# Regrouping of the Vector engine's one-hot builds and window adds in the edge-summing loop

A Trainium2 kernel in raw Bass, reviewed for correctness before it was run.

## The reference

~~~python
import numpy as np
import jax
import jax.numpy as jnp
def _softmax(x, axis=-1):
    return jax.nn.softmax(x, axis=axis)
def _gelu(x):
    return jax.nn.gelu(x, approximate=True)
def _silu(x):
    return jax.nn.silu(x)
def _sigmoid(x):
    return jax.nn.sigmoid(x)
def _layernorm(x, axis=-1, eps=1e-05):
    m = jnp.mean(x, axis=axis, keepdims=True)
    v = jnp.var(x, axis=axis, keepdims=True)
    return (x - m) / jnp.sqrt(v + eps)
def _scatter_add(tgt, idx, src, axis=0):
    return tgt.at[idx].add(src)
def _segment_sum(src, seg, n):
    return jax.ops.segment_sum(src, seg, n)
kernel_name = 'mk_gps_d1_gnn_r8_4dfa1a'
def setup_inputs(seed: int=0):
    np.random.seed(seed)
    _w = jnp.asarray
    def _rec_inputs():
        import jax
        import jax.numpy as jnp
        _gk = jax.random.key(seed)
        x = -0.000125 + 0.9999 * jax.random.normal(jax.random.fold_in(_gk, 1), (8192, 512), jnp.float32)
        src = jax.random.randint(jax.random.fold_in(_gk, 2), (131072,), 0, 8192, jnp.int32)
        dst = jax.random.randint(jax.random.fold_in(_gk, 3), (131072,), 0, 8192, jnp.int32)
        _o = jnp.argsort(dst, stable=True)
        src = src[_o]
        dst = dst[_o]
        edge_weight = jax.random.uniform(jax.random.fold_in(_gk, 12), (131072,), jnp.float32, 0.0, 0.999998)
        return (x, src, dst, edge_weight)
    x, src, dst, edge_weight = _rec_inputs()
    def _L0_gnn_setup():
        import jax, jax.numpy as jnp
        import numpy as np
        N_NODES = 8192
        N_EDGES = 65536
        FEAT_DIM = 512
        EMBED_DIM = 512
        key = jax.random.key(seed)
        k1, k2, k3, k4, k5 = jax.random.split(key, 5)
        x = jax.random.normal(k1, (N_NODES, FEAT_DIM), dtype=jnp.float32)
        limit = float(np.sqrt(6.0 / (EMBED_DIM + FEAT_DIM)))
        weight = jax.random.uniform(k2, (EMBED_DIM, FEAT_DIM), dtype=jnp.float32, minval=-limit, maxval=limit)
        row = jax.random.randint(k3, (N_EDGES,), 0, N_NODES, dtype=jnp.int64)
        col = jax.random.randint(k4, (N_EDGES,), 0, N_NODES, dtype=jnp.int64)
        vals = jax.random.uniform(k5, (N_EDGES,), dtype=jnp.float32)
        return {'x': x, 'weight': weight, 'row': row, 'col': col, 'vals': vals}
    _L0_gnn_all = _L0_gnn_setup()
    _L0_gnn_in = {k: v for k, v in _L0_gnn_all.items() if k in ('weight',)}
    del _L0_gnn_all
    def _L0_mix_setup():
        import jax, jax.numpy as jnp
        import numpy as np
        DIM = 512
        DIM_HEAD = 64
        HEADS = 8
        SCALE = 8.0
        DIM_INNER = DIM_HEAD * HEADS
        def _l2norm(t, axis=-1, eps=1e-12):
            return t / jnp.maximum(jnp.linalg.norm(t, axis=axis, keepdims=True), eps)
        key = jax.random.key(seed)
        k1, k2, k3, k4 = jax.random.split(key, 4)
        b, n = (8, 512)
        x = jax.random.normal(k1, (b, n, DIM), dtype=jnp.float32)
        gamma = jnp.ones((DIM,), dtype=jnp.float32)
        w_qkv = jax.random.normal(k2, (DIM, 3 * DIM_INNER), dtype=jnp.float32) * DIM ** (-0.5)
        temperature = jnp.ones((HEADS, 1, 1), dtype=jnp.float32)
        w_out = jax.random.normal(k3, (DIM_INNER, DIM), dtype=jnp.float32) * DIM_INNER ** (-0.5)
        return {'x': x, 'gamma': gamma, 'w_qkv': w_qkv, 'temperature': temperature, 'w_out': w_out}
    _L0_mix_all = _L0_mix_setup()
    _L0_mix_in = {k: v for k, v in _L0_mix_all.items() if k in ('gamma', 'w_qkv', 'temperature', 'w_out')}
    del _L0_mix_all
    def _L0_ffn_setup():
        import jax, jax.numpy as jnp
        import numpy as np
        CAPACITY_FACTOR = 1.25
        TOP_K = 2
        def _moe(x, Wg, W1, b1, W2, b2):
            B, T, D = x.shape
            N = Wg.shape[1]
            K = TOP_K
            BT = B * T
            BTK = BT * K
            C = int(np.ceil(CAPACITY_FACTOR * BTK / N))
            x_flat = x.reshape(BT, D)
            probs = jax.nn.softmax(x_flat @ Wg, axis=-1)
            vals, idx = jax.lax.top_k(probs, K)
            vals = vals / jnp.clip(vals.sum(-1, keepdims=True), 1e-09)
            a = idx.reshape(BTK)
            oh = jax.nn.one_hot(a, N, dtype=jnp.int32)
            rank = jnp.cumsum(oh, axis=0) - oh
            pos = jnp.take_along_axis(rank, a[:, None], axis=1)[:, 0]
            keep = pos < C
            dest = jnp.where(keep, a * C + pos, N * C)
            token = jnp.arange(BTK) // K
            buf = jnp.zeros((N * C, D), x.dtype).at[dest].set(x_flat[token], mode='drop')
            buf = buf.reshape(N, C, D)
            h = jax.nn.relu(jnp.einsum('ncd,ndh->nch', buf, W1) + b1[:, None, :])
            o = (jnp.einsum('nch,nhd->ncd', h, W2) + b2[:, None, :]).reshape(N * C, D)
            gathered = o[jnp.minimum(dest, N * C - 1)]
            w = vals.reshape(BTK) * keep.astype(x.dtype)
            y_flat = jax.ops.segment_sum(gathered * w[:, None], token, num_segments=BT)
            contrib = jax.ops.segment_sum(w, token, num_segments=BT)
            y_flat = jnp.where(contrib[:, None] <= 1e-12, x_flat, y_flat)
            return y_flat.reshape(B, T, D)
        key = jax.random.key(seed)
        ks = jax.random.split(key, 4)
        B, T, D, H, N = (8, 1024, 512, 512, 32)
        x = jax.random.normal(ks[0], (B, T, D), jnp.float32)
        Wg = jax.random.normal(ks[1], (D, N), jnp.float32) * 0.02
        W1 = jax.random.normal(ks[2], (N, D, H), jnp.float32) * 0.02
        b1 = jnp.zeros((N, H), jnp.float32)
        W2 = jax.random.normal(ks[3], (N, H, D), jnp.float32) * 0.02
        b2 = jnp.zeros((N, D), jnp.float32)
        return {'x': x, 'Wg': Wg, 'W1': W1, 'b1': b1, 'W2': W2, 'b2': b2}
    _L0_ffn_all = _L0_ffn_setup()
    _L0_ffn_in = {k: v for k, v in _L0_ffn_all.items() if k in ('Wg', 'W1', 'b1', 'W2', 'b2')}
    del _L0_ffn_all
    return {'x': x, 'src': src, 'dst': dst, 'edge_weight': edge_weight, 'L0_gnn_weight': _L0_gnn_in['weight'], 'L0_mix_gamma': _L0_mix_in['gamma'], 'L0_mix_w_qkv': _L0_mix_in['w_qkv'], 'L0_mix_temperature': _L0_mix_in['temperature'], 'L0_mix_w_out': _L0_mix_in['w_out'], 'L0_ffn_Wg': _L0_ffn_in['Wg'], 'L0_ffn_W1': _L0_ffn_in['W1'], 'L0_ffn_b1': _L0_ffn_in['b1'], 'L0_ffn_W2': _L0_ffn_in['W2'], 'L0_ffn_b2': _L0_ffn_in['b2']}
def reference(x, src, dst, edge_weight, L0_gnn_weight, L0_mix_gamma, L0_mix_w_qkv, L0_mix_temperature, L0_mix_w_out, L0_ffn_Wg, L0_ffn_W1, L0_ffn_b1, L0_ffn_W2, L0_ffn_b2):
    import jax
    import jax.numpy as jnp
    def _L0_gnn_ref(x, weight, row, col, vals):
        import jax, jax.numpy as jnp
        import numpy as np
        N_NODES = 8192
        N_EDGES = 65536
        FEAT_DIM = 512
        EMBED_DIM = 512
        h = jnp.einsum('nf,ef->ne', x, weight)
        msgs = vals[:, None] * h[col]
        out = jax.ops.segment_sum(msgs, row, num_segments=N_NODES)
        return out
    def _L0_mix_ref(x, gamma, w_qkv, temperature, w_out):
        import jax, jax.numpy as jnp
        import numpy as np
        DIM = 512
        DIM_HEAD = 64
        HEADS = 8
        SCALE = 8.0
        DIM_INNER = DIM_HEAD * HEADS
        def _l2norm(t, axis=-1, eps=1e-12):
            return t / jnp.maximum(jnp.linalg.norm(t, axis=axis, keepdims=True), eps)
        b, n, _ = x.shape
        xn = _l2norm(x) * DIM ** 0.5 * gamma
        qkv = xn @ w_qkv
        qkv = qkv.reshape(b, n, 3, HEADS, DIM_HEAD)
        qkv = jnp.transpose(qkv, (2, 0, 3, 4, 1))
        q, k, v = (qkv[0], qkv[1], qkv[2])
        q = _l2norm(q)
        k = _l2norm(k)
        q = q * jnp.exp(temperature)
        sim = jnp.einsum('bhdn,bhen->bhde', q, k) * SCALE
        attn = jax.nn.softmax(sim, axis=-1)
        out = jnp.einsum('bhde,bhen->bhdn', attn, v)
        out = jnp.transpose(out, (0, 3, 1, 2)).reshape(b, n, DIM_INNER)
        return out @ w_out
    def _L0_ffn_ref(x, Wg, W1, b1, W2, b2):
        import jax, jax.numpy as jnp
        import numpy as np
        CAPACITY_FACTOR = 1.25
        TOP_K = 2
        def _moe(x, Wg, W1, b1, W2, b2):
            B, T, D = x.shape
            N = Wg.shape[1]
            K = TOP_K
            BT = B * T
            BTK = BT * K
            C = int(np.ceil(CAPACITY_FACTOR * BTK / N))
            x_flat = x.reshape(BT, D)
            probs = jax.nn.softmax(x_flat @ Wg, axis=-1)
            vals, idx = jax.lax.top_k(probs, K)
            vals = vals / jnp.clip(vals.sum(-1, keepdims=True), 1e-09)
            a = idx.reshape(BTK)
            oh = jax.nn.one_hot(a, N, dtype=jnp.int32)
            rank = jnp.cumsum(oh, axis=0) - oh
            pos = jnp.take_along_axis(rank, a[:, None], axis=1)[:, 0]
            keep = pos < C
            dest = jnp.where(keep, a * C + pos, N * C)
            token = jnp.arange(BTK) // K
            buf = jnp.zeros((N * C, D), x.dtype).at[dest].set(x_flat[token], mode='drop')
            buf = buf.reshape(N, C, D)
            h = jax.nn.relu(jnp.einsum('ncd,ndh->nch', buf, W1) + b1[:, None, :])
            o = (jnp.einsum('nch,nhd->ncd', h, W2) + b2[:, None, :]).reshape(N * C, D)
            gathered = o[jnp.minimum(dest, N * C - 1)]
            w = vals.reshape(BTK) * keep.astype(x.dtype)
            y_flat = jax.ops.segment_sum(gathered * w[:, None], token, num_segments=BT)
            contrib = jax.ops.segment_sum(w, token, num_segments=BT)
            y_flat = jnp.where(contrib[:, None] <= 1e-12, x_flat, y_flat)
            return y_flat.reshape(B, T, D)
        return _moe(x, Wg, W1, b1, W2, b2)
    xn = _layernorm(x, axis=-1)
    x = x + _L0_gnn_ref(xn, L0_gnn_weight, src, dst, edge_weight) + _L0_mix_ref(xn[None], L0_mix_gamma, L0_mix_w_qkv, L0_mix_temperature, L0_mix_w_out)[0]
    x = x + _L0_ffn_ref(_layernorm(x, axis=-1)[None], L0_ffn_Wg, L0_ffn_W1, L0_ffn_b1, L0_ffn_W2, L0_ffn_b2)[0]
    return x
_drawn_inputs = setup_inputs
def setup_inputs(seed=0):
    import zlib
    import numpy as np
    out = dict(_drawn_inputs(seed))
    spreads = {'L0_mix_gamma': (1.0, 0.2),
     'L0_mix_temperature': (1.0, 0.2),
     'L0_ffn_b1': (0.0, 0.8),
     'L0_ffn_b2': (0.0, 0.292)}
    factors = {}
    for name, (base, spread) in spreads.items():
        noise = np.random.default_rng([zlib.crc32(name.encode()), seed]).standard_normal(out[name].shape)
        drawn = base * np.exp(spread * noise) if base else spread * noise
        out[name] = jnp.asarray(drawn.astype(out[name].dtype))
    for name, factor in factors.items():
        out[name] = (out[name] * factor).astype(out[name].dtype)
    return out
~~~

## The kernel before

This version passed the check below.

Parts that the change does not touch are left out, as marked.

~~~python
import concourse.bass as bass
from concourse import mybir
from contextlib import ExitStack
import math
P = 128
BANK = 512
D = 512
DC = D // P
class Chain:
    def __init__(self, eng, sem, passed=None):
        self.eng, self.sem, self.base, self.k, self.i, self.per = eng, sem, 0, 0, 0, 0
        self.passed = passed
    def at(self):
        return self.i * self.per + (self.base + self.k)
    def __call__(self, ins):
        ins.then_inc(self.sem, 1)
        self.k += 1
        self.eng.wait_ge(self.sem, self.at())
        if self.passed is not None and not isinstance(self.at(), int):
            self.eng.sem_inc(self.passed, 1)
    def round(self, i, per):
        if isinstance(i, int) and i == 0:
# ... lines 23 to 44 left out
def first(i):
    return isinstance(i, int) and i == 0
def build(nc, x, src, dst, edge_w, gnn_w, gamma, w_qkv, temp, w_out, Wg, W1, b1, W2, b2, out):
    f32, bf16, i32, u32 = mybir.dt.float32, mybir.dt.bfloat16, mybir.dt.int32, mybir.dt.uint32
    ALU, ACT, AX = mybir.AluOpType, mybir.ActivationFunctionType, mybir.AxisListType.X
    ds = bass.ds
    N = x.shape[0]
    NT = N // P
    E = src.shape[0]
    EC = E // P
    ET = EC + NT
    KC = 8
    HG = 4
    HC = HG * KC
    NB = EC // HC
    EARLY = 2
    HEADS, DH, SCALE = 8, 64, 8.0
    LN_EPS, L2_EPS = 1e-5, 1e-12
    NX = Wg.shape[1]
    CAP = int(math.ceil(1.25 * 2 * N / NX))
    CT = CAP // P
    HN = CAP // 2
    SLOTS = NX * CAP
    TQ = 16
    NQ = NT // TQ
    FAR = 65536.0
    H_d = nc.dram_tensor("h_rows", (N, D), f32, kind="Internal").ap()
    rec_d = nc.dram_tensor("edge_records", (P * ET, 4), f32, kind="Internal").ap()
    x1_d = nc.dram_tensor("x1_rows", (N, D), f32, kind="Internal").ap()
    zr = -(-SLOTS // (P * (NB - EARLY)))
    buf_all = nc.dram_tensor("expert_in", (P * zr * (NB - EARLY), D), f32, kind="Internal").ap()
    buf_d = buf_all[0:SLOTS, :]
    o_d = nc.dram_tensor("expert_out", (SLOTS, D), f32, kind="Internal").ap()
    ctx = ExitStack()
    with ctx:
        def sb(name, shape, dt):
            return ctx.enter_context(nc.sbuf_tensor(name, shape, dt))
        def sem(name):
            return ctx.enter_context(nc.semaphore(name))
        arena = sb("arena", [P, NT * D], f32)
        work = sb("work", [P, 14336], f32)
        ring = sb("ring", [P, 8, D], f32)
        def cut(t, at, n):
            return t[:, at:at + n]
        def v3(t, a):
            return t.rearrange("p (a b) -> p a b", a=a)
        acc = v3(arena[:, :], NT)
        oh_all = arena[:, :].bitcast(bf16)
        src_i = cut(work, 0, EC).bitcast(i32)
        srcl_f = cut(work, 0, EC)
# ... lines 95 to 99 left out
        o_rec = 4 * EC + EC // 2
        recs_flat = cut(work, o_rec, 4 * ET)
        recs = v3(recs_flat, ET)
        recs_i = v3(recs_flat.bitcast(u32), ET)
        o_wT = o_rec + 4 * ET
        wT = v3(cut(work, o_wT, 2048), DC)
        o_M = o_wT + 2048
# ... lines 107 to 117 left out
        o = 0
        wqkv = v3(cut(arena, o, 6144), DC); o += 6144
        wout = v3(cut(arena, o, 2048), DC); o += 2048
        G = v3(cut(arena, o, 2048), DC); o += 2048
        Tk = v3(cut(arena, o, 2048), DC); o += 2048
        prk = v3(cut(arena, o, 2048), DC); o += 2048
        prq = v3(cut(arena, o, 2048), DC); o += 2048
        wvT = v3(cut(arena, o, 2048), DC); o += 2048
        Bm = v3(cut(arena, o, 2048), DC); o += 2048
        kinv = cut(arena, o, 512); o += 512
        sim = v3(cut(arena, o, 256), DC); o += 256
        Abd = v3(cut(arena, o, 512), DC); o += 512
        oh = v3(cut(work, o_wT, 1024), 8)
        iotaT = cut(work, 0, ET)
        maskT = cut(work, ET, ET)
        wt_i = cut(work, 2 * ET, ET)[0:1, :].bitcast(i32)
        xsc = v3(cut(work, 0, TQ * D), TQ)
        L = v3(cut(work, TQ * D, NT * NX), NT)
        Lx, eq = (v3(cut(work, TQ * D + NT * NX + k * 512, 512), TQ) for k in range(2))
        Pfx = Lx
        OHA = v3(cut(work, TQ * D + NT * NX + 1024, 512).bitcast(bf16), 2)
# ... lines 139 to 145 left out
        o = 0
        w1s = [v3(cut(arena, o + k * 2048, 2048), DC) for k in range(2)]; o += 4096
        w2s = [v3(cut(arena, o + k * 2048, 2048), DC) for k in range(2)]; o += 4096
        bin_ = [v3(cut(arena, o + k * CT * D, CT * D), CT) for k in range(2)]; o += 2 * CT * D
        bT = v3(cut(arena, o, DC * CAP), DC); o += DC * CAP
        hT = v3(cut(arena, o, DC * CAP), DC); o += DC * CAP
        osb = [v3(cut(arena, o + k * CT * D, CT * D), CT) for k in range(2)]; o += 2 * CT * D
        b2s = [cut(arena, o + k * D, D) for k in range(2)]; o += 2 * D
        xr = v3(cut(arena, o, 2048), 4); o += 2048
        assert o <= NT * D
        fin = v3(cut(work, 0, 2048), 4)
        b1_sb = cut(work, o_h, D)[0:NX, :]
        ident = sb("ident", [P, P], f32)
        ones_f = sb("ones_f", [P, P], f32)
        iota_f = sb("iota_f", [P, P], f32)
        before = sb("before", [P, P], bf16)
        notbefore = sb("notbefore", [P, P], bf16)
# ... lines 163 to 190 left out
        bank = [ctx.enter_context(nc.psum_tensor(f"bank{k}", [P, BANK], f32)) for k in range(8)]
# ... lines 192 to 243 left out
        row_in = [sem(f"row_in{k}") for k in range(8)]
        oh_made = sem("oh_made")
        msg_summed = sem("msg_summed")
        acc_added = sem("acc_added")
        x1_out = sem("x1_out")
        var2_made = sem("var2_made")
# ... lines 250 to 282 left out
        ZR = -(-SLOTS // (P * (NB - EARLY)))
# ... lines 284 to 292 left out
        NCONST = 11
        block = ctx.enter_context(nc.Block())
        @block.sync
        def _(sp):
# ... lines 297 to 309 left out
            def a1_body(i):
                for s in range(2):
                    if not first(i):
                        sp.wait_ge(xh_made, i * 2 + (s - 1))
                    sp.dma_start(xt[:, s, :], x_t[i * 2 + s]).then_inc(a1_in[s], 16)
                if not (isinstance(i, int) and i >= NB - EARLY):
                    sp.dma_start(buf_z[i], zrow[:, None, :].to_broadcast([P, ZR, D])).then_inc(buf_filled, 16)
                if first(i):
# ... lines 318 to 343 left out
            sp.dma_start(b1_sb, b1[:, :]).then_inc(b1_in, 16)
            sp.wait_ge(acc_added, ET)
            for k in range(8):
                n = NT // 8
# ... lines 348 to 351 left out
            def e_body(i):
                for s in range(2):
# ... lines 354 to 365 left out
                    sp.dma_start(b2s[s], b2[ds(e, 1), :].to_broadcast([P, D])).then_inc(w2_in[s], 16)
                    if not (first(i) and s == 0):
                        sp.wait_ge(e_o, i * 2 * CT + s * CT)
                        sp.dma_start(o_e[i * 2 + (s - 1)], osb[1 - s]).then_inc(e_out[1 - s], 16)
# ... lines 370 to 384 left out
        def _(pool):
# ... lines 386 to 398 left out
            pool.iota(iota_b[:, :], [[1, NT]], base=0, channel_multiplier=0,
                      allow_small_or_imprecise_dtypes=True).then_inc(const_made, 1)
            pool.iota(iota_f[:, :], [[1, P]], base=0, channel_multiplier=0,
                      allow_small_or_imprecise_dtypes=True).then_inc(const_made, 1)
            pool.memset(rec_st[:, :, :, :], 0.0).then_inc(const_made, 1)
            pool.memset(b1T[:, :, :], 0.0).then_inc(const_made, 1)
            pool.memset(recs_flat, 0.0).then_inc(fill_made, 1)
            pool.wait_ge(fill_made, 1)
            pool.memset(recs[:, :, 1:2], -1.0).then_inc(fill_made, 1)
            pool.memset(zrow, 0.0).then_inc(fill_made, 1)
            pool.iota(rev[:, :], [[-1, NX]], base=NX, channel_multiplier=0,
# ... lines 410 to 428 left out
            for k in range(2):
                pool.wait_ge(scat[k], 16 * HC * (NB // 2))
            pool.iota(iotaT, [[1, ET]], base=0, channel_multiplier=0,
                      allow_small_or_imprecise_dtypes=True).then_inc(iota_t, 1)
            for k in range(2):
                pool.wait_ge(h_out[k], 16 * (NT // 2))
            pool.wait_ge(acc_set, NT)
            def c_body(i):
                for h in range(2):
                    hold(pool, idx_made, i * 2 + (h + 1), pool_passed)
                    for k in range(4):
                        s = h * 4 + k
                        if not first(i):
                            hold(pool, msg_summed, i * 8 + (s - 7), pool_passed)
                        pool.indirect_dma_start(
                            ring[:, s, :], None, H_d,
                            bass.IndirectOffsetOnAxis(idx_st[:, h, k:k + 1], 0)).then_inc(row_in[s], 16)
            rounds(pool, ET // 8, c_body)
            pool.wait_ge(buf_filled, 16 * (NB - EARLY))
            def d_body(q):
# ... lines 449 to 482 left out
        def _(act):
# ... lines 484 to 535 left out
            def idx_body(i):
                for h in range(2):
# ... lines 538 to 540 left out
                    act.copy(idx_st[:, h, :], recs_i[:, ds(i * 8 + h * 4, 4), 0]).then_inc(idx_made, 1)
            rounds(act, ET // 8, idx_body)
            act.wait_ge(b1_turned, 1)
            act.copy(b1T[:, :, :].rearrange("p c e -> p (c e)"), bank[7][:, 0:DC * NX]).then_inc(b1T_made, 1)
# ... lines 545 to 554 left out
            def d_body(q):
                act.wait_ge(var2_made, q + 1)
                act.activation(sA[:, 0:TQ], sB[:, 0:TQ], ACT.Sqrt, bias=eps[:, 0:1], scale=1.0).then_inc(sd2_made, 1)
                for k in range(TQ):
                    n = q * TQ + k
                    act.wait_ge(xs_turned, n + 1)
                    if not (first(q) and k < 2):
                        act.wait_ge(gated, n - 1)
                    act.copy(xT2[:, k % 2, :], bank[k % 2][:, :]).then_inc(xsT_made, 1)
# ... lines 564 to 566 left out
            def e_body(i):
                for s in range(2):
                    for g in range(8):
                        hc, hf = g // 2, g % 2
                        act.wait_ge(e_up, i * 16 + (s * 8 + g + 1))
                        if g == 0 and not (first(i) and s == 0):
                            act.wait_ge(e_down, i * 2 * CT + s * CT)
                        act.sem_inc(act_passed, 1)
# ... lines 575 to 587 left out
        def _(dve):
            step = Chain(dve, dve_step)
            dve.wait_ge(const_made, NCONST)
            def moments(step, stat, mean, var, a, b):
                step(dve.tensor_tensor(a, stat[:, :, 1], stat[:, :, 4], ALU.subtract))
                step(dve.tensor_tensor(mean, stat[:, :, 1], stat[:, :, 4], ALU.add))
                step(dve.tensor_scalar(mean, mean, 0.5, None, ALU.mult))
                step(dve.tensor_tensor(a, a, a, ALU.mult))
                step(dve.tensor_scalar(a, a, 0.25, None, ALU.mult))
                step(dve.tensor_tensor(b, stat[:, :, 2], stat[:, :, 5], ALU.add))
                step(dve.scalar_tensor_tensor(out=var, in0=b, scalar=1.0 / D, in1=a, op0=ALU.mult, op1=ALU.add))
            dve.wait_ge(edges_in, 48)
            sh = P.bit_length() - 1
# ... lines 601 to 605 left out
            def oh_body(i):
                for c in range(HG):
                    g = i * HG + c
                    dve.tensor_tensor(oh_all[:, ds(g * 512, 512)].rearrange("p (k w) -> p k w", k=KC),
                                      win_bf[:, ds(g * KC, KC)][:, :, None].to_broadcast([P, KC, NT]), io,
                                      ALU.is_equal).then_inc(oh_built, 1)
            rounds(dve, NB, oh_body)
            dve.wait_ge(totals_made, 1)
            step(dve.tensor_copy(tot_sb.rearrange("p k w -> p (k w)"), bank[0][:, :]))
            step(dve.memset(init_sb[:, 0, :], 0.0))
            for m in range(KC - 1):
                step(dve.tensor_tensor(init_sb[:, m + 1, :], init_sb[:, m, :], tot_sb[:, m, :], ALU.add))
            step(dve.tensor_tensor(wtot[:, :], init_sb[:, KC - 1, :], tot_sb[:, KC - 1, :], ALU.add))
            step(dve.tensor_scalar(wtot[:, :], wtot[:, :], float(P - 1), None, ALU.add))
            step(dve.tensor_copy(nt_i[:, :], wtot[:, :]))
            step(dve.tensor_scalar(nt_i[:, :], nt_i[:, :], sh, None, ALU.logical_shift_right))
            step(dve.tensor_copy(wtot[:, :], nt_i[:, :]))
            step(dve.memset(sA[:, :], 0.0))
            step(dve.tensor_tensor_scan(ends[:, :], wtot[:, :], sA[:, :], 0.0, ALU.add, ALU.add))
            step(dve.tensor_tensor(sA[:, :], ends[:, :], wtot[:, :], ALU.subtract))
            step(dve.tensor_scalar(sA[:, :], sA[:, :], float(P), None, ALU.mult))
            dve.tensor_tensor(init_sb, init_sb, sA[:, None, :].to_broadcast([P, KC, NT]),
                              ALU.add).then_inc(init_made, 1)
            def rank_group(n, c):
                g = n * HG + c
# ... lines 631 to 634 left out
                step(dve.tensor_reduce(rk_f[:, c * KC:(c + 1) * KC],
                                       prod[:, c % 2, :].rearrange("p (k w) -> p k w", k=KC), AX, ALU.add))
            def addresses(n):
                step(dve.tensor_copy(rk_i[:, 0:HC], rk_f[:, :]))
                step(dve.tensor_scalar(rk_i[:, HC:2 * HC], rk_i[:, 0:HC], sh, None, ALU.logical_shift_right))
                step(dve.tensor_scalar(rk_i[:, 0:HC], rk_i[:, 0:HC], P - 1, None, ALU.bitwise_and))
                step(dve.scalar_tensor_tensor(out=addr_all[:, ds(n * HC, HC)], in0=rk_i[:, 0:HC], scalar=float(ET),
                                              in1=rk_i[:, HC:2 * HC], op0=ALU.mult, op1=ALU.add))
                dve.sem_inc(addr_made, 1)
            for n in range(EARLY):
# ... lines 645 to 649 left out
                    dve.wait_ge(xs_in[k], i * 16 + 16)
                    dve.bn_stats(stat1[:, ds(i * 8 + k, 1), :].rearrange("p a s -> p (a s)"),
                                 ring[:, k, :]).then_inc(stat_read, 1)
            rounds(dve, NT // 8, s_body)
            dve.wait_ge(stat_read, NT)
            moments(step, stat1, mean1[:, :], l2s[:, :], sA[:, :], sB[:, :])
            dve.sem_inc(var_made, 1)
            dve.wait_ge(sd_made, 2)
            step(dve.reciprocal(rstd1[:, :], sA[:, :]))
            step(dve.tensor_tensor(sB[:, :], sB[:, :], rstd1[:, :], ALU.mult))
            step(dve.tensor_scalar(sB[:, :], sB[:, :], L2_EPS, None, ALU.max))
            step(dve.reciprocal(l2s[:, :], sB[:, :]))
            step(dve.tensor_scalar(l2s[:, :], l2s[:, :], float(D) ** 0.5, None, ALU.mult))
            step(dve.tensor_tensor(xhs[:, :], l2s[:, :], rstd1[:, :], ALU.mult))
            def a1_body(i, ranks=True):
                if ranks:
                    step.round(i, HG + 4)
                for s in range(2):
                    n = i * 2 + s
                    dve.wait_ge(a1_in[s], i * 16 + 16)
                    if not first(i):
                        dve.wait_ge(xn_turned, i * 2 + (s - 1))
                    dve.tensor_scalar(xn[:, s, :], xt[:, s, :], mean1[:, ds(n, 1)], rstd1[:, ds(n, 1)],
                                      ALU.subtract, ALU.mult).then_inc(xn_made, 1)
                    if not first(i):
                        dve.wait_ge(gram_done, i * 2 + (s - 1))
                    dve.tensor_scalar(xh[:, s, :], xt[:, s, :], mean1[:, ds(n, 1)], xhs[:, ds(n, 1)],
                                      ALU.subtract, ALU.mult).then_inc(xh_made, 1)
                    if ranks:
                        rank_group(i + EARLY, 2 * s)
                        rank_group(i + EARLY, 2 * s + 1)
                if ranks:
                    addresses(i + EARLY)
            rounds(dve, NB - EARLY, a1_body)
            step.end(NB - EARLY)
            for i in range(NB - EARLY, NT // 2):
                a1_body(i, ranks=False)
            dve.wait_ge(qkv_in, 32)
            dve.wait_ge(small_in, 16 * 4)
            for m in range(DC):
                dve.tensor_scalar(wqkv[:, m, :], wqkv[:, m, :], gcol[:, m:m + 1], None,
                                  ALU.mult).then_inc(qkv_scaled, 1)
            dve.wait_ge(qkv_scaled, DC)
            for m in range(DC):
                dve.wait_ge(m_act, 9 + m)
                dve.tensor_tensor(prk[:, m, :], bank[m][:, :], wqkv[:, m, D:2 * D], ALU.mult).then_inc(m_dve, 1)
            for m in range(DC):
                dve.wait_ge(m_pe, 8 + m + 1)
                dve.tensor_tensor(prq[:, m, :], bank[4 + m][:, :], wqkv[:, m, 0:D], ALU.mult).then_inc(m_dve, 1)
            step(dve.memset(Abd, 0.0))
            dve.wait_ge(m_pe, 13)
            dve.tensor_scalar(qs[:, :], bank[4][:, 0:DC], 0.0, None, ALU.max).then_inc(m_dve, 1)
            dve.tensor_scalar(kinv, bank[5][:, :], 0.0, None, ALU.max).then_inc(m_dve, 1)
            dve.wait_ge(m_act, 14)
            step(dve.tensor_scalar(qs[:, :], qs[:, :], L2_EPS, None, ALU.max))
            step(dve.reciprocal(qs[:, :], qs[:, :]))
            step(dve.tensor_tensor(qs[:, :], qs[:, :], tcol[:, :], ALU.mult))
            step(dve.tensor_scalar(qs[:, :], qs[:, :], SCALE, None, ALU.mult))
            dve.wait_ge(m_act, 15)
            step(dve.tensor_scalar(kinv, kinv, L2_EPS, None, ALU.max))
            step(dve.reciprocal(kinv, kinv))
            dve.wait_ge(m_pe, 17)
            for m in range(DC):
                for lo in (0, DH):
                    r = slice(lo, lo + DH)
                    step(dve.tensor_tensor(sim[r, m, :], bank[m][r, lo:lo + DH],
                                           kinv[r, m * P + lo:m * P + lo + DH], ALU.mult))
                step(dve.tensor_scalar(sim[:, m, :], sim[:, m, :], qs[:, m:m + 1], None, ALU.mult))
            step(dve.tensor_reduce(mx[:, :], sim, AX, ALU.max))
            dve.tensor_tensor(sim, sim, mx[:, :, None].to_broadcast([P, DC, DH]),
                              ALU.subtract).then_inc(m_dve, 1)
            dve.wait_ge(m_act, 16)
            step(dve.tensor_reduce(mx[:, :], sim, AX, ALU.add))
            step(dve.reciprocal(mx[:, :], mx[:, :]))
            for m in range(DC):
                for lo in (0, DH):
                    r = slice(lo, lo + DH)
                    dve.tensor_scalar(Abd[r, m, lo:lo + DH], sim[r, m, :], mx[r, m:m + 1], None,
                                      ALU.mult).then_inc(m_dve, 1)
            def a2_body(i):
                for s in range(2):
                    n = i * 2 + s
                    dve.wait_ge(a2_in[s], i * 16 + 16)
                    if not first(i):
                        dve.wait_ge(yn_turned, i * 2 + (s - 1))
                    dve.tensor_scalar(xn[:, s, :], xt[:, s, :], mean1[:, ds(n, 1)], rstd1[:, ds(n, 1)],
                                      ALU.subtract, ALU.mult).then_inc(yn_made, 1)
                for s in range(2):
                    n = i * 2 + s
                    dve.wait_ge(mix_summed, n + 1)
                    dve.scalar_tensor_tensor(
                        out=acc[:, ds(n, 1), :].rearrange("p a d -> p (a d)"), in0=bank[2 + s][:, :],
                        scalar=l2s[:, ds(n, 1)], in1=xt[:, s, :], op0=ALU.mult, op1=ALU.add).then_inc(acc_set, 1)
            rounds(dve, NT // 2, a2_body)
            dve.wait_ge(acc_set, NT)
            dve.wait_ge(iota_t, 1)
            dve.wait_ge(ecol_made, 1)
            step(dve.tensor_copy(ecol[:, :], bank[0][0:NT, 0:1]))
            dve.tensor_scalar(maskT[0:NT, :], iotaT[0:NT, :], ecol[:, 0:1], None, ALU.is_ge).then_inc(mask_made, 1)
            dve.wait_ge(wt_summed, 1)
            for c0 in range(0, ET, BANK):
                n = min(BANK, ET - c0)
                step(dve.tensor_scalar(wt_i[:, c0:c0 + n], bank[1 + c0 // BANK][0:1, 0:n], float(NT - 1), float(D),
                                       ALU.min, ALU.mult))
            dve.wait_ge(recs_in, 16)
            def onehots(i, h):
                for k in range(4):
                    s = h * 4 + k
                    t = i * 8 + s
                    if not first(i):
                        dve.wait_ge(msg_summed, i * 8 + (s - 7))
                    dve.tensor_scalar(oh[:, s, :], iota_f[:, :], recs[:, ds(t, 1), 1], recs[:, ds(t, 1), 2],
                                      ALU.is_equal, ALU.mult).then_inc(oh_made, 1)
            win_reg = [dve.alloc_register(f"window{k}") for k in range(8)]
            def windows(t, n):
                dve.load(win_reg[:n], wt_i[0:1, ds(t, n)])
                return [dve.snap(r, min_val=0, max_val=(NT - 1) * D) for r in win_reg[:n]]
            def adds(offs, i, h, back=0):
                for k, off in enumerate(offs):
                    s = h * 4 + k
                    t = i * 8 + (s - back)
                    dve.wait_ge(msg_summed, t + 1)
                    if not (isinstance(t, int) and t == 0):
                        dve.wait_ge(acc_added, t)
                    dve.tensor_tensor(arena[:, ds(off, D)], arena[:, ds(off, D)], bank[s][:, :],
                                      ALU.add).then_inc(acc_added, 1)
            def c_body(i):
                offs = windows(i * 8 - (0 if first(i) else 4), 4 if first(i) else 8)
                onehots(i, 0)
                if not first(i):
                    adds(offs[:4], i, 1, 8)
                onehots(i, 1)
                adds(offs[-4:], i, 0)
            rounds(dve, ET // 8, c_body)
            adds(windows(ET - 4, 4), ET // 8, 1, 8)
            dve.wait_ge(acc_added, ET)
            step_n = Chain(dve, norm_step)
            step_r = Chain(dve, route_step)
            def norm_body(q):
                step_n.round(q, 9)
                at = ds(q * TQ, TQ)
                for k in range(TQ):
                    dve.bn_stats(stat2[:, k, :], acc[:, ds(q * TQ + k, 1), :].rearrange("p a d -> p (a d)")
                                 ).then_inc(stat_read, 1)
                dve.wait_ge(stat_read, q * TQ + (NT + TQ))
                moments(step_n, stat2, mean2[:, at], sB[:, 0:TQ], sA[:, 0:TQ], nb2[:, at])
                dve.sem_inc(var2_made, 1)
                dve.wait_ge(sd2_made, q + 1)
                step_n(dve.reciprocal(rstd2[:, at], sA[:, 0:TQ]))
                step_n(dve.scalar_tensor_tensor(out=nb2[:, at], in0=mean2[:, at], scalar=-1.0, in1=rstd2[:, at],
                                                op0=ALU.mult, op1=ALU.mult))
                for k in range(TQ):
                    n = q * TQ + k
                    if not (first(q) and k < 2):
                        dve.wait_ge(xs_turned, n - 1)
                    dve.tensor_scalar(xs2[:, k % 2, :], acc[:, ds(n, 1), :].rearrange("p a d -> p (a d)"),
                                      mean2[:, ds(n, 1)], rstd2[:, ds(n, 1)], ALU.subtract,
                                      ALU.mult).then_inc(xs_made, 1)
            def over_e(v):
                return v[:, :, None].to_broadcast([P, TQ, NX])
            def route_body(q):
                step = step_r
                step.round(q, 56)
                at = ds(q * TQ, TQ)
                revb = rev[:, None, :].to_broadcast([P, TQ, NX])
                top, share, slot, rank, tmp = small
                dve.wait_ge(L_made, q + 1)
                for j, l_ in enumerate((L[:, at, :], Lx)):
                    step(dve.tensor_reduce(top[:, j, :], l_, AX, ALU.max))
                    step(dve.tensor_tensor(eq, l_, over_e(top[:, j, :]), ALU.is_equal))
                    step(dve.tensor_tensor(eq, eq, revb, ALU.mult))
                    step(dve.tensor_reduce(slot[:, j, :], eq, AX, ALU.max))
                    step(dve.tensor_tensor(v3(OHA[:, j, :], TQ), revb, over_e(slot[:, j, :]), ALU.is_equal))
                    if j == 0:
                        step(dve.scalar_tensor_tensor(out=Lx, in0=v3(OHA[:, 0, :], TQ), scalar=-3e38, in1=l_,
                                                      op0=ALU.mult, op1=ALU.add))
                dve.sem_inc(oha_made, 1)
                step(dve.tensor_tensor(share[:, 1, :], top[:, 1, :], top[:, 0, :], ALU.subtract))
                step(dve.tensor_tensor(Lx, L[:, at, :], over_e(top[:, 0, :]), ALU.subtract))
                dve.sem_inc(lsub_made, 1)
                step(dve.tensor_scalar(slot, slot, -1.0, float(NX), ALU.mult, ALU.add))
                dve.wait_ge(exp_made, q * 2 + 2)
                step(dve.tensor_reduce(tmp[:, 0, :], Lx, AX, ALU.add))
                step(dve.reciprocal(share[:, 0, :], tmp[:, 0, :]))
                step(dve.tensor_tensor(share[:, 1, :], share[:, 1, :], share[:, 0, :], ALU.mult))
                step(dve.tensor_tensor(tmp[:, 0, :], share[:, 0, :], share[:, 1, :], ALU.add))
                step(dve.tensor_scalar(tmp[:, 0, :], tmp[:, 0, :], 1e-9, None, ALU.max))
                step(dve.reciprocal(tmp[:, 1, :], tmp[:, 0, :]))
                step(dve.tensor_tensor(share, share, tmp[:, 1, :][:, None, :].to_broadcast([P, 2, TQ]), ALU.mult))
                dve.wait_ge(pfx_made, q + 1)
                if first(q):
                    step(dve.memset(Cx[:, 0, :], 0.0))
                else:
                    step(dve.tensor_copy(Cx[:, 0, :], Cx[:, TQ, :]))
                for k in range(TQ):
                    step(dve.tensor_tensor(Cx[:, k + 1, :], Cx[:, k, :], bank[6][:, k * NX:(k + 1) * NX], ALU.add))
                step(dve.tensor_tensor(Pfx, v3(bank[5][:, :], TQ), Cx[:, 0:TQ, :], ALU.add))
                for j in range(2):
                    step(dve.tensor_tensor(eq, v3(OHA[:, j, :], TQ), Pfx, ALU.mult))
                    step(dve.tensor_reduce(rank[:, j, :], eq, AX, ALU.add))
                step(dve.scalar_tensor_tensor(out=slot, in0=slot, scalar=float(CAP), in1=rank, op0=ALU.mult,
                                              op1=ALU.add))
                step(dve.tensor_scalar(rank, rank, float(CAP), None, ALU.is_lt))
                step(dve.tensor_tensor(share, share, rank, ALU.mult))
                step(dve.scalar_tensor_tensor(out=slot, in0=rank, scalar=-FAR, in1=slot, op0=ALU.mult,
                                              op1=ALU.add))
                step(dve.tensor_scalar(slot, slot, FAR, None, ALU.add))
                step(dve.tensor_copy(sidx[:, :, at], slot))
                step(dve.tensor_scalar(gidx[:, :, at], slot, float(SLOTS - 1), None, ALU.min))
                dve.sem_inc(route_made, 1)
                step(dve.tensor_copy(wts[:, :, at], share))
                step(dve.tensor_tensor(tmp[:, 0, :], share[:, 0, :], share[:, 1, :], ALU.add))
                step(dve.tensor_scalar(tmp[:, 0, :], tmp[:, 0, :], 1e-12, None, ALU.is_le))
                step(dve.tensor_tensor(tmp[:, 1, :], tmp[:, 0, :], rstd2[:, at], ALU.mult))
                step(dve.tensor_scalar(ca[:, at], tmp[:, 1, :], 1.0, None, ALU.add))
                step(dve.tensor_tensor(cb[:, at], tmp[:, 0, :], nb2[:, at], ALU.mult))
            lagged(dve, NQ, norm_body, route_body)
            def bias_add(i, s):
                for c in range(CT):
                    n = i * 2 * CT + (s * CT + c)
                    dve.wait_ge(e_down, n + 1)
                    if c == 0:
                        dve.wait_ge(w2_in[s], i * 32 + 32)
                        if not first(i):
                            dve.wait_ge(e_out[s], i * 16)
                    dve.tensor_tensor(osb[s][:, c, :], bank[6 + (s * CT + c) % 2][:, :], b2s[s],
                                      ALU.add).then_inc(e_o, 1)
            def e_body(i):
                for s in range(2):
                    for c in range(CT):
                        n = i * 2 * CT + (s * CT + c)
                        dve.wait_ge(e_turned, n + 1)
                        if c == 0 and not (first(i) and s == 0):
                            dve.wait_ge(e_up, i * 16 + s * 8)
                        dve.tensor_copy(bT[:, :, c * P:(c + 1) * P],
                                        v3(bank[(s * CT + c) % 2][:, :], DC)).then_inc(e_bT, 1)
                    if s == 1:
                        bias_add(i, 0)
                    elif not first(i):
                        for c in range(CT):
# ... lines 890 to 894 left out
                            dve.tensor_tensor(osb[1][:, c, :], bank[6 + (CT + c) % 2][:, :], b2s[1],
                                              ALU.add).then_inc(e_o, 1)
            def last_two(i):
                return not (isinstance(i, int) and i < 2)
            e_body(0)
            e_body(1)
# ... lines 901 to 903 left out
            def f_body(i):
                step.round(i, 4)
                for k in range(4):
# ... lines 907 to 909 left out
                    step(dve.scalar_tensor_tensor(out=fin[:, k, :], in0=ring[:, 2 * k, :],
                                                  scalar=wts[:, 0, ds(t, 1)], in1=fin[:, k, :],
                                                  op0=ALU.mult, op1=ALU.add))
                    dve.scalar_tensor_tensor(out=fin[:, k, :], in0=ring[:, 2 * k + 1, :],
                                             scalar=wts[:, 1, ds(t, 1)], in1=fin[:, k, :],
                                             op0=ALU.mult, op1=ALU.add).then_inc(fin_made, 1)
            rounds(dve, NT // 4, f_body)
            step.end(NT // 4)
        @block.tensor
        def _(pe):
# ... lines 920 to 958 left out
            def a1_body(i, ranks=True):
                r = i + EARLY
                for s in range(2):
                    n = i * 2 + s
                    pe.wait_ge(xn_made, n + 1)
                    if not (first(i) and s == 0):
                        pe.wait_ge(xT_made, n)
                    for m in range(DC):
# ... lines 967 to 1049 left out
            pe.wait_ge(mask_made, 1)
            for c0 in range(0, ET, BANK):
                n = min(BANK, ET - c0)
                last = mm(bank[1 + c0 // BANK][0:1, 0:n], ones_f[0:NT, 0:1], maskT[0:NT, c0:c0 + n], True, True)
            last.then_inc(wt_summed, 1)
            def c_body(i):
                for s in range(8):
                    t = i * 8 + s
                    pe.wait_ge(oh_made, t + 1)
                    pe.wait_ge(row_in[s], i * 16 + 16)
                    if not first(i):
                        pe.wait_ge(acc_added, i * 8 + (s - 7))
                    mm(bank[s][:, :], oh[:, s, :], ring[:, s, :], True, True).then_inc(msg_summed, 1)
            rounds(pe, ET // 8, c_body)
            pe.wait_ge(acc_added, ET)
            pe.wait_ge(b1_in, 16)
            pe.wait_ge(small_in, 16 * 4)
# ... lines 1067 to 1070 left out
            def gate_body(q):
                def turn_tile(k):
                    n = q * TQ + k
                    pe.wait_ge(xs_made, n + 1)
                    if not (first(q) and k < 2):
                        pe.wait_ge(xsT_made, n - 1)
                    for m in range(DC):
# ... lines 1078 to 1080 left out
                for k in range(TQ):
                    if k + 1 < TQ:
                        turn_tile(k + 1)
                    pe.wait_ge(xsT_made, q * TQ + (k + 1))
                    if k == 0 and not first(q):
                        pe.wait_ge(L_made, q)
                    for m in range(DC):
# ... lines 1088 to 1102 left out
            def down(i, s):
                w = s % 2
                for c in range(CT):
# ... lines 1106 to 1108 left out
                    n = i * 2 * CT + (s * CT + c)
                    if not (isinstance(n, int) and n < 2):
                        pe.wait_ge(e_o, n - 1)
                    for k in range(DC):
# ... lines 1113 to 1115 left out
            def e_body(i):
                for s in range(2):
                    pe.wait_ge(bin_in[s], i * 16 + 16)
                    for c in range(CT):
                        n = i * 2 * CT + (s * CT + c)
                        if not (isinstance(n, int) and n < 2):
                            pe.wait_ge(e_bT, n - 1)
                        for k in range(DC):
                            last = turn(bank[(s * CT + c) % 2][:, k * P:(k + 1) * P],
                                        bin_[s][:, c, k * P:(k + 1) * P])
                        last.then_inc(e_turned, 1)
                    if not (first(i) and s == 0):
                        down(i, s - 1)
                    pe.wait_ge(w1_in[s], i * 16 + 16)
                    pe.wait_ge(e_bT, i * 2 * CT + (s + 1) * CT)
                    for g in range(8):
                        hc, hf = g // 2, g % 2
                        n = i * 16 + (s * 8 + g)
                        if not (isinstance(n, int) and n < 4):
                            pe.wait_ge(e_h, n - 3)
                        for k in range(DC):
# ... lines 1137 to 1141 left out
_INS = ['x', 'src', 'dst', 'edge_weight', 'L0_gnn_weight', 'L0_mix_gamma', 'L0_mix_w_qkv', 'L0_mix_temperature',
        'L0_mix_w_out', 'L0_ffn_Wg', 'L0_ffn_W1', 'L0_ffn_b1', 'L0_ffn_W2', 'L0_ffn_b2']
def kernel(**inputs):
# ... lines 1145 to 1150 left out
    for name in _INS:
        a = _np.ascontiguousarray(inputs[name])
        arrays[f"in_{name}"] = a
        args.append(nc.dram_tensor(f"in_{name}", a.shape, _mybir.dt.from_np(a.dtype), kind="ExternalInput").ap())
    shape = tuple(inputs['x'].shape)
    args.append(nc.dram_tensor("out_rows", shape, _mybir.dt.float32, kind="ExternalOutput").ap())
# ... lines 1157 to 1160 left out
~~~

## The change

In the edge phase, the Vector engine builds a weighted one-hot matrix for each tile of 128 edges, and TensorE multiplies it with the gathered rows. The Vector engine then adds the product into the accumulator window of that tile. The change splits the groups of four into single steps, so each one-hot build is followed at once by one add from four tiles earlier. TensorE then receives its next one-hot and gets a PSUM bank back at an even pace, instead of in bursts of four. The order of the adds, the slots, the banks and the semaphores stay as they were.

~~~diff
--- before.py
+++ after.py
@@ -751,38 +751,37 @@
                 n = min(BANK, ET - c0)
                 step(dve.tensor_scalar(wt_i[:, c0:c0 + n], bank[1 + c0 // BANK][0:1, 0:n], float(NT - 1), float(D),
                                        ALU.min, ALU.mult))
             dve.wait_ge(recs_in, 16)
-            def onehots(i, h):
-                for k in range(4):
-                    s = h * 4 + k
-                    t = i * 8 + s
-                    if not first(i):
-                        dve.wait_ge(msg_summed, i * 8 + (s - 7))
-                    dve.tensor_scalar(oh[:, s, :], iota_f[:, :], recs[:, ds(t, 1), 1], recs[:, ds(t, 1), 2],
-                                      ALU.is_equal, ALU.mult).then_inc(oh_made, 1)
+            def onehot(i, s):
+                t = i * 8 + s
+                if not first(i):
+                    dve.wait_ge(msg_summed, i * 8 + (s - 7))
+                dve.tensor_scalar(oh[:, s, :], iota_f[:, :], recs[:, ds(t, 1), 1], recs[:, ds(t, 1), 2],
+                                  ALU.is_equal, ALU.mult).then_inc(oh_made, 1)
             win_reg = [dve.alloc_register(f"window{k}") for k in range(8)]
             def windows(t, n):
                 dve.load(win_reg[:n], wt_i[0:1, ds(t, n)])
                 return [dve.snap(r, min_val=0, max_val=(NT - 1) * D) for r in win_reg[:n]]
-            def adds(offs, i, h, back=0):
-                for k, off in enumerate(offs):
-                    s = h * 4 + k
-                    t = i * 8 + (s - back)
-                    dve.wait_ge(msg_summed, t + 1)
-                    if not (isinstance(t, int) and t == 0):
-                        dve.wait_ge(acc_added, t)
-                    dve.tensor_tensor(arena[:, ds(off, D)], arena[:, ds(off, D)], bank[s][:, :],
-                                      ALU.add).then_inc(acc_added, 1)
+            def add(off, i, s, back=0):
+                t = i * 8 + (s - back)
+                dve.wait_ge(msg_summed, t + 1)
+                if not (isinstance(t, int) and t == 0):
+                    dve.wait_ge(acc_added, t)
+                dve.tensor_tensor(arena[:, ds(off, D)], arena[:, ds(off, D)], bank[s][:, :],
+                                  ALU.add).then_inc(acc_added, 1)
             def c_body(i):
                 offs = windows(i * 8 - (0 if first(i) else 4), 4 if first(i) else 8)
-                onehots(i, 0)
-                if not first(i):
-                    adds(offs[:4], i, 1, 8)
-                onehots(i, 1)
-                adds(offs[-4:], i, 0)
+                for k in range(4):
+                    onehot(i, k)
+                    if not first(i):
+                        add(offs[k], i, 4 + k, 8)
+                for k in range(4):
+                    onehot(i, 4 + k)
+                    add(offs[k - 4], i, k)
             rounds(dve, ET // 8, c_body)
-            adds(windows(ET - 4, 4), ET // 8, 1, 8)
+            for k, off in enumerate(windows(ET - 4, 4)):
+                add(off, ET // 8, 4 + k, 8)
             dve.wait_ge(acc_added, ET)
             step_n = Chain(dve, norm_step)
             step_r = Chain(dve, route_step)
             def norm_body(q):
~~~

## The check

The check is the build for the chip, then a run in the instruction-level simulator with its race detector on. The run must end, and the outputs must be finite and agree with the reference within bounds. The ways it can end:

A. it passes
B. a data race: two accesses to the same memory (SBUF, PSUM or DRAM) that nothing orders, a PSUM bank conflict among them
C. a semaphore race: a wait that different increments can meet, or an increment or clear that is not ordered with a wait and can change what the wait sees
D. deadlock or hang: instructions wait on each other for ever, whether the build finds the cycle, the simulator stops, or the run times out
E. NaN or inf turns up in an output or on the way
F. wrong values: finite, but they differ from the reference by more than the check allows
G. a read of memory that was never written or still holds another tile's data, or an access out of bounds
H. the build refuses the kernel: no space, an operand or instruction that the hardware rules do not allow, or a check of the builder such as low-precision accumulation
I. the chip stops the program with an error

## The review, before the run

Constants: EC = 1024, NT = 64, ET = 1088, so the loop has 136 trips of 8 tiles. Tile t = 8i + s uses `oh` slot s, `ring` slot s and `bank[s]`.

**Deadlock, the first risk of a regrouping.**
- The new Vector order on trip i is onehot 8i, add 8i-4, onehot 8i+1, add 8i-3, and so on to onehot 8i+7, add 8i+3. Every add of tile t directly follows the onehot of tile t+4.
- Add t waits `msg_summed` ≥ t+1. Matmul t needs `oh_made` ≥ t+1, and t+5 builds have been issued by then. It needs `acc_added` ≥ t-7, and adds through t-1 precede it. It also needs its gathered row.
- The gather for tile t waits `msg_summed` ≥ t-7 and an index copy made by ScalarE. Neither visibly depends on a later one-hot or add.
- Onehot t waits `msg_summed` ≥ t-7, that is matmul t-8. The add just before it (tile t-5) already required t-4, so this wait is always met.
- Trip 0 builds 0 to 3, then 4, add 0, 5, add 1, 6, add 2, 7, add 3. Add 0 needs only matmul 0. There is no cycle.

**Counts.**
- `oh_made` gets 8 per trip, 1088 in all, in tile order.
- `acc_added` gets 4 on trip 0, 8 on each of 135 trips, and 4 in the tail: 4 + 1080 + 4 = 1088 = ET. This meets `wait_ge(acc_added, ET)` on every engine that waits for it.
- The tail calls `add(off, ET // 8, 4 + k, 8)`, so t = 1084 to 1087, reading banks 4 to 7.

**Window offsets.**
- Trip 0 loads four offsets, and `offs[k - 4]` selects 0 to 3.
- Later trips load eight from tile 8i-4. `offs[k]` gives tiles 8i-4 to 8i-1, and `offs[k - 4]` gives entries 4 to 7, which are tiles 8i to 8i+3. This matches `t = i * 8 + (s - back)` in both halves.
- The registers are snapped before any use and are reloaded only at the next `windows` call, as before.

**`oh` slots.** The write of slot s waits for matmul t-8, the last reader, through `wait_ge(msg_summed, i * 8 + (s - 7))`. The reader waits `oh_made` ≥ t+1. Safe.

**PSUM banks.**
- PE writes `bank[s]` after `acc_added` ≥ t-7, so add t-8 has read it. The add reads after `msg_summed` ≥ t+1.
- While add t reads its bank, PE can be no further than tile t+7, which is another bank.
- On trip 0, banks 0 to 3 held the window counts. The Vector reads of them finish under `step` and `mask_made` before the first one-hot.

**Accumulator.** Two tiles can share a window, so adds must be serial. `dve.wait_ge(acc_added, t)` still makes each add wait for all earlier ones. The one-hot between two adds touches only `oh`, `iota_f` and `recs`. The summation order is the same, so the numerics do not move.

**Aliasing.** `oh` lies at columns 8960 to 9983 of `work`, `recs` at 4608 to 8959, and `wt_i` at 2176 to 3263. They are disjoint. Later users of this space follow the final `acc_added` wait, which implies every matmul and therefore every one-hot has finished.

**Vector engine hazards.** Full-partition operands start at partition 0, so the Trainium skill's page on VectorE perf modes gives no mixed-quadrant hang. Adjacent onehot and add instructions share no written bytes.

**Build.** Instruction shapes, operand types and the set of register-valued waits are unchanged; only their order differs. The number of snapped registers is the same. The shown code has no remaining use of `onehots` or `adds`.

The place that deserves the least trust is the pairing of `offs` with tiles across the trip boundary. It checks out for trip 0, for the general trip and for the tail. A small residue remains for the omitted `rounds` and `hold` helpers and for register lowering.

Chances: A 94%, B 1%, C 1%, D 1%, E 0.3%, F 1%, G 0.5%, H 1%, I 0.2%.

Forecast: A.

## The result

The version passed the check.

## Why

The version before the change passed the same check. The change keeps every operand, wait and increment of the loop and moves only the order in which the Vector engine issues them. So the question is whether the new order still feeds every wait.

**Progress.** A general trip now issues build 8i, add 8i-4, build 8i+1, add 8i-3, and so on to build 8i+7, add 8i+3.
- When add t waits at `dve.wait_ge(msg_summed, t + 1)`, builds through t+4 precede it in the loop, and in the tail all 1088 do. TensorE's `pe.wait_ge(oh_made, t + 1)` is therefore fed from earlier Vector code.
- TensorE also asks for `acc_added` of t-7 and for the gathered row. Adds through t-1 come earlier on the Vector engine. The gather of row t asks, in the loop printed, for `msg_summed` of t-7 (after trip 0) and an index copy.
- In the old loop the builds ran between t+4 and t+7 when add t was reached. The new order holds the lead at its old minimum.

Leaving the `8` out of `add(offs[k], i, 4 + k, 8)` would have made t equal 8i+4+k. In Vector code that add's wait comes first and build 8i+4+k comes later. The wait needs a product whose one-hot stands behind it, so the engine would stop for ever (not run).

**Tile to window.** `windows` loads four offsets on trip 0 and eight from tile 8i-4 afterwards. `offs[k]` is then tile 8i-4+k, and `offs[k - 4]` is tile 8i+k in both cases. Writing `offs[k]` in the second half would be right on trip 0, and on every later trip would use the offset of a tile four earlier. Sums would land in wrong rows wherever those offsets differ (not run).

**Counts.** There are 136 trips. `oh_made` reaches 8 × 136 = 1088. `acc_added` reaches 4 + 135 × 8 + 4 = 1088, which meets `dve.wait_ge(acc_added, ET)`. The tail uses t = 1084 to 1087, banks 4 to 7 and offsets 1084 to 1087. In the loop code printed, each of `oh_made`, `msg_summed` and `acc_added` is raised by one engine in tile order.

**One-hot slots.** Build t overwrites the slot that matmul t-8 read, under `dve.wait_ge(msg_summed, i * 8 + (s - 7))`. After trip 0, the add just before it has already waited for `msg_summed` of t-4.

**Banks.** From trip 1 on, TensorE rewrites a bank only after `pe.wait_ge(acc_added, i * 8 + (s - 7))`, and the add reads only after its own `msg_summed` wait. While add t reads, TensorE is limited to tile t+4 by the builds issued, and tiles t+1 to t+4 use other banks.

**Accumulator.** Neighbouring tiles may share a window. `dve.wait_ge(acc_added, t)` still serialises all adds, and they run in the same order, so the sums are unchanged. Without that wait, no other wait shown would order one add's write before the next add's read of a shared window. The one-hot now between them writes only `oh` (columns 8960 to 9983 of `work`), clear of `recs` (4608 to 8959) and `wt_i` (2176 to 3263).

The evidence does not settle whether the new order is faster. It also does not show the bodies of `rounds` and `hold`, nor what ScalarE waits for before an index copy; that these work here rests on the two passing runs.

## On a chip

The pass shows nothing about time on a chip. The Trainium skill's SBUF page says a Vector instruction in a two-port mode keeps GpSimd from writing DMA descriptors, and `tensor_scalar` on SBUF data can enter such a mode. Whether the one-hot builds, now spread between the adds, delay the gathers in this way rests on nothing shown.

## The review in hindsight

The forecast was right. The deciding step was "Every add of tile t directly follows the onehot of tile t+4." It turned a reordering into one fixed distance, from which, together with the kept waits, progress, slot reuse and the limit on TensorE's lead follow. The separate check of `offs` on trip 0, on a general trip and in the tail closed a place where the new indexing could have gone wrong without any stop.

Three details were loose but harmless. The review says that "banks 0 to 3 held the window counts". Bank 0 held the column copied to `ecol`, and the counts, in pieces of 512, 512 and 64, were in banks 1 to 3. All those reads still precede the first one-hot. The rule about tile t+4 does not hold for the four tail adds, which follow no build; all builds are done by then. The limit given for TensorE, "no further than tile t+7", is true but not tight, since the builds issued hold it to t+4.

## What to carry to other kernels

When grouped steps on one engine are split and interleaved, write the new order as a fixed distance between producer and consumer tiles. Then check that each wait is fed by something earlier in code order on its own engine or by another engine that is not itself waiting, directly or through a third engine, on code that comes after the wait. Check index expressions apart on the first trip, a general trip and the tail, because a form such as `offs[k - 4]` must fit lists of two lengths. If every wait and increment is kept, total counts can be compared directly with the version that passed; whether each count still stands for the same instruction is a separate check.
